# A change to a kernel

A Trainium2 kernel in raw Bass. Each change is traced through the code before it is run; then its result is given, and at the end why.

## The inputs

From the reference program:

~~~python
kernel_name = 'mk_adj_preln_d4_adj_r2_29eb0b'
~~~

The reference program's inputs, by name, type and shape:

~~~text
x: float32 [16, 512, 128]
adj: float32 [512, 512]
L0_gnn_Wg0: float32 [128, 128]
L0_gnn_bg0: float32 [128]
L0_gnn_Wg1: float32 [128, 128]
L0_gnn_bg1: float32 [128]
L0_gnn_Wih: float32 [4, 512, 128]
L0_gnn_Whh: float32 [4, 512, 128]
L0_gnn_bih: float32 [4, 512]
L0_gnn_bhh: float32 [4, 512]
L1_gnn_W: float32 [128, 128]
L1_gnn_a: float32 [256, 1]
L2_gnn_W1: float32 [256, 128]
L2_gnn_b1: float32 [256]
L2_gnn_g1: float32 [256]
L2_gnn_be1: float32 [256]
L2_gnn_W2: float32 [128, 256]
L2_gnn_b2: float32 [128]
L2_gnn_g2: float32 [128]
L2_gnn_be2: float32 [128]
L3_gnn_Wqkv: float32 [128, 384]
L3_gnn_Wo: float32 [128, 128]
~~~

## The kernel

This version passes the check below. Parts that the changes do not touch are left out, as marked.

~~~python
from contextlib import ExitStack
import concourse.bass as bass
from concourse import mybir
F32 = mybir.dt.float32
F32R = mybir.dt.float32r
ALU = mybir.AluOpType
ACT = mybir.ActivationFunctionType
P = 128
NB, T, D = 16, 512, 128
CH = T // P
SKIP = 4
HALVES = 2
# ... lines 13 to 22 left out
class Step:
    def __init__(self, j, slot):
        self.j, self.slot = j, slot
    def has(self, lag):
        return not isinstance(self.j, int) or 0 <= self.j - lag < NB
    def b(self, lag):
        return self.j - lag
    def ring(self, lag, n):
        return (self.slot - lag) % n
    def from_(self, lag, n):
        return not isinstance(self.j, int) or self.j - lag >= n
def pipeline(eng, start, unroll, lags, step, between=lambda j: None, first=0):
# ... lines 35 to 37 left out
    with eng.Fori(0, (NB - start) // unroll) as i:
        for k in range(unroll):
            step(Step(i * unroll + (start + k), start + k))
    for j in range(NB, NB + lags):
        step(Step(j, j))
        between(j)
def program(nc, x, adj, Wg0, bg0, Wg1, bg1, Wih, Whh, bih, bhh, gat_W, gat_a,
            W1, b1, g1, be1, W2, b2, g2, be2, Wqkv, Wo, out):
    ctx = ExitStack()
    with ctx:
# ... lines 48 to 52 left out
        X = sb("x_stream", [P, NB, CH, D])
        A = sb("adj_rows", [P, CH, T])
        Ath = sb("adjT_hi", [P, CH, T], F32R)
        Atl = sb("adjT_lo", [P, CH, T], F32R)
        Ch = sb("col_hi", [P, NB, T], F32R)
        Cl = sb("col_lo", [P, NB, T], F32R)
# ... lines 59 to 63 left out
        lstm_bias = sb("lstm_bias", [P, SKIP, 4])
# ... lines 65 to 93 left out
        bst1 = sb("bn1_stats", [P, HALVES, NB, 6])
        bst2 = sb("bn2_stats", [P, NB, 6])
# ... lines 96 to 103 left out
        SR = sb("scratch_r", [P, 8192], F32R)
        SF = sb("scratch_f", [P, 9728])
        def carve(t, at, *dims):
            n = 1
            for d in dims:
                n *= d
            v = t[:, at:at + n]
            names = "abcd"[:len(dims)]
            if len(dims) > 1:
                v = v.rearrange(f"p ({' '.join(names)}) -> p {' '.join(names)}",
                                **{c: d for c, d in zip(names, dims)})
            return v
        Hh, Hl = carve(SR, 0, 2, CH, D), carve(SR, 1024, 2, CH, D)
        Gh, Gl = carve(SR, 2048, 2, T), carve(SR, 3072, 2, T)
        Zh, Zl = carve(SR, 4096, 2, T), carve(SR, 5120, 2, T)
        Yh, Yl = carve(SR, 6144, 2, CH, D), carve(SR, 7168, 2, CH, D)
        WXh, WXl = carve(SR, 0, SKIP, T), carve(SR, 2048, SKIP, T)
        WHh, WHl = carve(SR, 4096, SKIP - 1, T), carve(SR, 5632, SKIP - 1, T)
        STh = carve(SR, 7168, 2, T)
        STl = sb("state_lo", [P, 2, T], F32R)
        Nh, Nl = carve(SR, 0, 2, CH, D), carve(SR, 1024, 2, CH, D)
        Rh, Rl = carve(SR, 2048, 2, HALVES, T), carve(SR, 4096, 2, HALVES, T)
        N = carve(SF, 0, 4, CH, D)
        T1 = carve(SF, 2048, 2, T)
        T2 = carve(SF, 3072, 2, T)
        wih_rows = carve(SF, 4096, 16, P)
        whh_rows = carve(SF, 6144, 12, P)
        diag_blocks = carve(SF, 7680, CH, P)
        deg_rows = carve(SF, 8192, T)
        dinv_cols = deg_rows
        deg_t = carve(SF, 8704, T)
        dinv_all = deg_t
        loops = carve(SF, 5120, CH, P)
        Th = carve(SF, 3072, CH, T)
        gcn_w32 = carve(SF, 2048, 2, P)
        vec_rows = carve(SF, 2304, P)
        bhh_rows = carve(SF, 2432, P)
        bias_deg = carve(SF, 9216, T)
        stage_w = carve(SF, 1024, 8, P)
        tw = stage_w[:, 0:4, :]
        TG = carve(SF, 0, 2, 4, T)
        CC = carve(SF, 4096, 2, T)
        TC = carve(SF, 5120, 2, T)
# ... lines 147 to 158 stand in the diff
        RZ = carve(SF, 2048, 2, HALVES, T)
        in_adj, in_vec, in_gcn_w, in_small = sem("in_adj"), sem("in_vec"), sem("in_gcn_w"), sem("in_small")
        in_lstm = sem("in_lstm")
        in_x0 = sem("in_x0")
        in_x = [sem(f"in_x_quarter{i}") for i in range(4)]
        in_adj2 = sem("in_adj2")
        consts = sem("consts")
        pool_chain = sem("pool_chain")
        dve_chain = sem("dve_chain")
        diag_ready = sem("diag_ready")
        prep_mm = sem("prep_mm")
        prep_hi = sem("prep_hi")
        prep_done = sem("prep_done")
        deg_ready, dinv_ready, dinv_col = sem("deg_ready"), sem("dinv_ready"), sem("dinv_col")
        ln_stats_done = sem("ln_stats_done")
        ln_sums, ln_square, ln_quarter = sem("ln_sums"), sem("ln_square"), sem("ln_quarter_done")
        ln_dvar, ln_root, ln_rstd = sem("ln_dvar_done"), sem("ln_root_done"), sem("ln_rstd_done")
        ln_scale_ready = sem("ln_scale_ready")
        ln_normed = sem("ln_normed")
        pads = []
        def apart(dve):
            pads.append(len(pads) % 32)
            dve.memset(pad[0:1, pads[-1]:pads[-1] + 1], 0.0)
        def ln_stats(dve, st, lag, nth):
            b, r = st.b(lag), st.ring(lag, 2)
            n = nth * NB + b
            if nth or st.from_(lag, 2):
                dve.wait_ge(ln_sums, n - 1)
            apart(dve)
            for c in range(CH):
                i = dve.bn_stats(stats[:, r, c, :], X[:, bass.ds(b, 1), c, :].rearrange("p o d -> p (o d)"))
            i.then_inc(ln_stats_done, 1)
        def ln_scale(pool, st, lag, nth):
            b, r = st.b(lag), st.ring(lag, 2)
            n = nth * NB + b
# ... lines 194 to 209 left out
            if nth or st.from_(lag, 2):
                pool.wait_ge(ln_normed, n - 1)
# ... lines 212 to 214 left out
        def ln_apply(act, st, lag, nth, ring):
            b, r = st.b(lag), st.ring(lag, 2)
            n = nth * NB + b
            act.wait_ge(ln_scale_ready, n + 1)
            for c in range(CH):
                i = act.activation(N[:, st.ring(lag, ring), c, :],
                                   X[:, bass.ds(b, 1), c, :].rearrange("p o d -> p (o d)"),
                                   ACT.Relu, bias=nbias[:, r, c:c + 1], scale=rstd[:, r, c:c + 1])
            i.then_inc(ln_normed, 1)
# ... lines 224 to 231 left out
        gcn_z, gcn_z_sum, gcn_z_hi, gcn_z_split = sem("gcn_z"), sem("gcn_z_sum"), sem("gcn_z_hi"), sem("gcn_z_split")
# ... lines 233 to 242 left out
        h_full, h_hi, h_split = sem("h_full"), sem("h_hi"), sem("h_split")
# ... lines 244 to 248 left out
        l2_hi, l2_split = sem("l2_h_hi"), sem("l2_h_split")
        l2_agg, l2_agg_hi, l2_agg_split = sem("l2_agg"), sem("l2_agg_hi"), sem("l2_agg_split")
        l2_z, l2_zstats = sem("l2_z"), sem("l2_z_stats")
        bn_chain, bn_var, bn_rs, bn_ready = sem("bn_chain"), sem("bn_var"), sem("bn_rs"), sem("bn_ready")
        l2_z2, l2_relu, l2_r_hi, l2_r_split = sem("l2_z2"), sem("l2_relu"), sem("l2_r_hi"), sem("l2_r_split")
        l2_o, l2_o_hi, l2_o_stats, l2_o_split = sem("l2_o"), sem("l2_o_hi"), sem("l2_o_stats"), sem("l2_o_split")
        causal_ready, mask_ready = sem("causal_ready"), sem("mask_ready")
        out_dma = sem("out_dma")
        block = ctx.enter_context(nc.Block())
        GATES = (0, 2, 1, 3)
        def lstm_units(p):
            nb = {1: 1, 2: 2, 3: 2, 4: 4}[p]
            return nb, T // p, NB // (2 * nb)
        SUB, GAT0 = {1: 0}, {1: 0}
        for _p in range(1, SKIP + 1):
            _r = lstm_units(_p)[2]
            SUB[_p + 1] = SUB[_p] + _r * _p * 2
            GAT0[_p + 1] = GAT0[_p] + _r * 2 * (4 * _p - 1)
        def lstm_walk(p, emit):
            R_ = lstm_units(p)[2]
            emit(0)
            return R_
        def col_view(t, p, r, k, s):
            nb, nw, _ = lstm_units(p)
            v = t[:, bass.ds((r * 2 + k) * nb, nb), 0:nw * p]
            return v.rearrange("q b (w s) -> q b w s", s=p)[:, :, :, s]
        def tile_view(v, p):
            nb, nw, _ = lstm_units(p)
            return v[:, 0:nb * nw].rearrange("q (b w) -> q b w", b=nb)
        def lstm_loop(eng, body):
            for p in range(1, SKIP + 1):
                R_ = lstm_units(p)[2]
                body(p, 0)
                if R_ == 2:
                    body(p, 1)
                else:
                    with eng.Fori(1, R_) as r:
                        body(p, r)
        GROUPS = [("adj", 0), ("adj", 1), ("adj", 2), ("adj", 3), ("vec", 0), ("bg1", 0), ("rowsum", 0),
                  ("colsum", 0), ("diag", 0), ("deg", 0), ("tw", 0), ("dinv", 0), ("bnw", 0), ("fold", 0),
# ... lines 289 to 298 stand in the diff
        def _(sp):
            xv = x.rearrange("b (c p) d -> p b c d", p=P)
            sp.dma_start(X[:, 0, :, :], xv[:, 0, :, :]).then_inc(in_x0, 16)
            sp.dma_start(A[:, :, :], adj.rearrange("(c p) s -> p c s", p=P)).then_inc(in_adj, 16)
            sp.dma_start(gcn_w32[:, 0, :], Wg0).then_inc(in_gcn_w, 16)
            sp.dma_start(gcn_w32[:, 1, :], Wg1).then_inc(in_gcn_w, 16)
            for q in range(4):
                for b in range(max(4 * q, 1), 4 * q + 4):
                    sp.dma_start(X[:, b, :, :], xv[:, b, :, :]).then_inc(in_x[q], 16)
                if q == 0:
                    r = 0
                    for ap, n in ((bih.rearrange("l (g d) -> (l g) d", d=P), 16), (bg0.rearrange("(o d) -> o d", o=1), 1),
                                  (b1.rearrange("(o d) -> o d", o=2), 2), (g1.rearrange("(o d) -> o d", o=2), 2),
                                  (be1.rearrange("(o d) -> o d", o=2), 2), (b2.rearrange("(o d) -> o d", o=1), 1),
                                  (g2.rearrange("(o d) -> o d", o=1), 1), (be2.rearrange("(o d) -> o d", o=1), 1),
                                  (gat_a.rearrange("(k o) u -> k (o u)", k=2), 2)):
                        sp.dma_start(vec_rows[r:r + n, :], ap).then_inc(in_vec, 16)
                        r += n
                    sp.dma_start(bhh_rows[0:16, :], bhh.rearrange("l (g d) -> (l g) d", d=P)).then_inc(in_vec, 16)
                    sp.dma_start(bg1_row[:, :], bg1.rearrange("(o d) -> o d", o=1)).then_inc(in_vec, 16)
                if q == 0:
                    sp.dma_start(gat_w[:, :], gat_W).then_inc(in_small, 16)
                    sp.dma_start(wo32[:, :], Wo).then_inc(in_small, 16)
                    sp.dma_start(stage_w[:, 0, :], gat_W).then_inc(in_small, 16)
                    sp.dma_start(stage_w[:, 4:6, :], W1.rearrange("(h p) d -> p h d", p=P)).then_inc(in_small, 16)
                    sp.dma_start(stage_w[:, 6:8, :], W2.rearrange("o (h d) -> o h d", h=2)).then_inc(in_small, 16)
                    sp.dma_start(stage_w[:, 1:4, :], Wqkv.rearrange("c (k d) -> c k d", k=3)).then_inc(in_small, 16)
            sp.dma_start(wih_rows[:, :, :], Wih.rearrange("l (g p) d -> p (l g) d", p=P)).then_inc(in_lstm, 16)
            sp.dma_start(whh_rows[:, :, :], Whh[1:SKIP].rearrange("l (g p) d -> p (l g) d", p=P)).then_inc(in_lstm, 16)
            sp.wait_ge(gat["final"], NB)
            sp.dma_start(A[:, :, :], adj.rearrange("(c p) s -> p c s", p=P)).then_inc(in_adj2, 16)
            ov = out.rearrange("b (c p) d -> p b c d", p=P)
            with sp.Fori(0, NB) as b:
                sp.wait_ge(att["final"], b + 1)
                sp.dma_start(ov[:, bass.ds(b, 1), :, :], X[:, bass.ds(b, 1), :, :]).then_inc(out_dma, 16)
            sp.wait_ge(out_dma, 16 * NB)
        @block.gpsimd
        def _(pool):
            pool.memset(ones[:, :], 1.0).then_inc(consts, 1)
            pool.memset(neg_half[:, :], -0.5).then_inc(consts, 1)
            pool.memset(d_eps[:, :], D * EPS).then_inc(consts, 1)
            pool.memset(quarter_d[:, :], D / 4).then_inc(consts, 1)
            pool.memset(sqrt_d[:, :], float(D) ** 0.5).then_inc(consts, 1)
            pool.wait_ge(consts, 1)
            pool.affine_select(out=ident[:, :], in_=ones[:, :], compare_op=ALU.is_equal, fill=0.0, base=0,
                               pattern=[[-1, P]], channel_multiplier=1).then_inc(consts, 1)
            pool.wait_ge(consts, 6)
            def gcn_step(st):
                if st.has(0):
                    ln_scale(pool, st, 0, 0)
            pipeline(pool, 2, 2, 0, gcn_step)
            pool.wait_ge(deg_ready, 1)
            pool.tensor_tensor(dinv[:, :], deg[:, :], neg_half[:, :], ALU.pow).then_inc(dinv_ready, 1)
# ... lines 352 to 364 stand in the diff
            pool.tensor_tensor(brs[:, 0:2], bve[:, 0:2], neg_half[:, 0:2], ALU.pow).then_inc(bn_rs, 1)
            pool.wait_ge(in_adj2, 16)
            for c in range(CH):
                blk = A[:, c, c * P:(c + 1) * P]
                pool.affine_select(out=blk, in_=blk, compare_op=ALU.is_ge, fill=NEG, base=0,
                                   pattern=[[-1, P]], channel_multiplier=1).then_inc(causal_ready, 1)
            pool.wait_ge(bn_var, 2)
            pool.tensor_tensor(brs[:, 2:3], bve[:, 2:3], neg_half[:, 0:1], ALU.pow).then_inc(bn_rs, 1)
            def att_step(st):
                if st.has(0):
                    b = st.b(0)
                    if st.from_(0, 1):
                        pool.wait_ge(att["col"], b)
                    pool.tensor_tensor(OS, colb(Ch, b).bitcast(F32), colb(Cl, b).bitcast(F32),
                                       ALU.add).then_inc(att["bn_in"], 1)
                if st.has(1):
                    ln_scale(pool, st, 1, 3)
            pool.wait_ge(l2_o_split, NB)
            pipeline(pool, 4, 2, 1, att_step)
        @block.tensor
        def _(pe):
            pe.wait_ge(consts, 6)
            def transposes4(bk, srcs):
                for i, s in enumerate(srcs):
                    mm = pe.transpose(bank[bk][:, i * P:(i + 1) * P], s, ident[:, :])
                return mm
            def prepare(groups):
# ... lines 392 to 398 stand in the diff
                        pe.transpose(bk[:, 0:NVEC], vec_rows[0:NVEC, :], ident[0:NVEC, 0:NVEC])
                        mm = pe.transpose(bk[:, BHH_COL:BHH_COL + 16], bhh_rows[0:16, :], ident[0:16, 0:16])
                    elif kind == "adj":
                        if c == 0:
                            pe.wait_ge(in_adj, 16)
                        mm = transposes4(BANKS[g], [A[:, t, c * P:(c + 1) * P] for t in range(CH)])
                    elif kind == "rowsum":
                        for c in range(CH):
                            pe.matmul(bk[:, :], ones_r[:, :], Ath[:, c, :], start=(c == 0), stop=False)
                            mm = pe.matmul(bk[:, :], ones_r[:, :], Atl[:, c, :], start=False, stop=(c == CH - 1))
                    elif kind == "colsum":
                        for c in range(CH):
                            mm = pe.matmul(bk[:, :], ones[:, :], A[:, c, :], start=(c == 0), stop=(c == CH - 1))
                    elif kind == "diag":
                        pe.wait_ge(diag_ready, 1)
                        mm = pe.matmul(bk[:, :], ones[:, :], diag_blocks.rearrange("p a b -> p (a b)"),
                                       start=True, stop=True)
                    elif kind == "bg1":
                        mm = pe.matmul(bk[:, 0:P], ones[0:1, :], bg1_row[:, :], start=True, stop=True)
                    elif kind == "tw":
                        pe.wait_ge(in_small, 16 * 6)
                        mm = transposes4(BANKS[g], [stage_w[:, i, :] for i in range(4)])
                    elif kind == "bnw":
                        mm = transposes4(BANKS[g], [stage_w[:, i, :] for i in range(4, 8)])
                    elif kind == "fold":
                        pe.matmul(bk[:, 0:2], tw[:, 0, :], V[:, COL["a"]:COL["a"] + 2], start=True, stop=True)
                        pe.matmul(bk[:, P:2 * P], tw[:, 1, :], tw[:, 2, :], start=True, stop=True)
                        mm = pe.matmul(bk[:, 2 * P:3 * P], tw[:, 3, :], wo32[:, :], start=True, stop=True)
                    elif kind == "deg":
                        mm = transposes4(BANKS[g], [deg_rows[:, c * P:(c + 1) * P] for c in range(CH)])
                    elif kind == "dinv":
                        pe.wait_ge(dinv_col, 1)
                        mm = transposes4(BANKS[g], [dinv_cols[:, c * P:(c + 1) * P] for c in range(CH)])
                    elif kind == "ahat":
# ... lines 433 to 435 left out
                    elif kind == "wih":
# ... lines 437 to 442 left out
            def gcn_step(st):
                if st.has(2):
                    b, r = st.b(2), st.ring(2, 2)
                    pe.wait_ge(gcn_h, b + 1)
                    if st.from_(2, 2):
                        pe.wait_ge(gcn_agg_split, b - 1)
                    for c in range(CH):
                        mm = product(pe, bank[r][:, :], (Hh[:, r, c, :], Hl[:, r, c, :]), (Ath[:, c, :], Atl[:, c, :]),
                                     c == 0, c == CH - 1)
                    mm.then_inc(gcn_agg, 1)
                if st.has(3):
                    b, r = st.b(3), st.ring(3, 2)
                    pe.wait_ge(gcn_agg_split, b + 1)
                    if st.from_(3, 2):
                        pe.wait_ge(gcn_z_sum, b - 1)
                    product(pe, bank[2 + r][:, :], (gcn_wh[:, 0, :], gcn_wl[:, 0, :]),
                            (Gh[:, r, :], Gl[:, r, :])).then_inc(gcn_z, 1)
                if st.has(4):
                    b, r = st.b(4), st.ring(4, 2)
                    pe.wait_ge(gcn_z_split, b + 1)
                    if st.from_(4, 2):
                        pe.wait_ge(gcn_y_sum, b - 1)
                    for c in range(CH):
                        cs = slice(c * P, (c + 1) * P)
                        mm = product(pe, bank[4 + r][:, cs], (Zh[:, r, cs], Zl[:, r, cs]),
                                     (gcn_wh[:, 1, :], gcn_wl[:, 1, :]))
                    mm.then_inc(gcn_y, 1)
                if st.has(5):
                    b, r = st.b(5), st.ring(5, 2)
                    pe.wait_ge(gcn_y_split, b + 1)
                    if st.from_(5, 1):
                        pe.wait_ge(gcn_o_split, b)
                    for c in range(CH):
                        mm = product(pe, bank[6][:, :], (Yh[:, r, c, :], Yl[:, r, c, :]), (Ath[:, c, :], Atl[:, c, :]),
                                     c == 0, c == CH - 1)
                    mm.then_inc(gcn_o, 1)
            pipeline(pe, 6, 2, 5, gcn_step, lambda j: prepare(WITH_GCN.get(j, ())))
            pe.wait_ge(gcn_o_split, NB)
            pe.wait_ge(in_lstm, 32)
            prepare(LSTM_WEIGHTS)
            pe.wait_ge(prep_done, 21)
            def lstm_pair(p, r):
                nb, nw, _ = lstm_units(p)
                if p > 1:
                    per = 2 * (p - 1) * nb // lstm_units(p - 1)[0]
                    pe.wait_ge(h_split, SUB[p - 1] + per * (r + 1))
                for s in range(p):
                    for k in range(2):
                        q = SUB[p] + (r * p + s) * 2 + k
                        if not (p == 1 and isinstance(r, int) and r == 0):
                            pe.wait_ge(all_gates, q - 1)
                        gates = [g for g in GATES if s > 0 or g != 1]
                        xs = (col_view(Ch, p, r, k, s), col_view(Cl, p, r, k, s))
                        for g in gates:
                            o = tile_view(bank[4 * k + g], p)
                            gs = slice(g * P, (g + 1) * P)
                            mm = product(pe, o, (WXh[:, p - 1, gs], WXl[:, p - 1, gs]), xs, True, s == 0)
                            if s == 0:
                                mm.then_inc(gate_mm, 1)
                        if s > 0:
                            pe.wait_ge(h_split, q - 1)
                            hs = (tile_view(STh[:, k, :], p), tile_view(STl[:, k, :], p))
                            for g in gates:
                                o = tile_view(bank[4 * k + g], p)
                                gs = slice(g * P, (g + 1) * P)
                                product(pe, o, (WHh[:, p - 2, gs], WHl[:, p - 2, gs]), hs, False,
                                        True).then_inc(gate_mm, 1)
            lstm_loop(pe, lstm_pair)
            def back_to_rows(st, s):
                b = st.b(0)
                pe.wait_ge(s["col"], b + 1)
                if st.from_(0, 1):
                    pe.wait_ge(s["x_new"], b)
                transposes4(0, [HT[:, c * P:(c + 1) * P] for c in range(CH)]).then_inc(s["t1"], 1)
            def rows_to_col(st, s, nth):
                b, r = st.b(1), st.ring(1, 4)
                pe.wait_ge(ln_normed, nth * NB + b + 1)
                if st.from_(1, 1):
                    pe.wait_ge(s["nt"], b)
                transposes4(1, [N[:, r, c, :] for c in range(CH)]).then_inc(s["t2"], 1)
            def attend(st, s):
# ... lines 524 to 528 left out
                for c in range(CH):
                    t0 = 0 if s is gat else c * P
                    mm = pe.matmul(bank[7][:, t0:T], N[:, r, c, :], PT[:, c, t0:T], start=(c == 0), stop=(c == CH - 1))
# ... lines 532 to 537 left out
            def probs_t(st, s, c, bk):
# ... lines 539 to 542 left out
                elif st.from_(3, 1):
# ... lines 544 to 547 left out
            def gat_step(st):
# ... lines 549 to 563 left out
                if st.has(1):
# ... lines 565 to 568 left out
                    pe.matmul(bank[2 + r][:, :], gat_v2[:, :], NT, start=True, stop=True)
                    if st.has(0):
                        pe.wait_ge(gat["x_new"], b + 2)
                    for c in range(CH):
                        mm = pe.matmul(bank[0][:, c:c + 1], NT[:, c * P:(c + 1) * P], gat_v[:, 0:1],
# ... lines 574 to 577 left out
            def l2_step(st):
                if st.has(2):
# ... lines 580 to 583 left out
                    for c in range(CH):
                        mm = product(pe, bank[r][:, :], (Nh[:, r, c, :], Nl[:, r, c, :]), (Ath[:, c, :], Atl[:, c, :]),
                                     c == 0, c == CH - 1)
                    mm.then_inc(l2_agg, 1)
# ... lines 588 to 596 left out
            def gat_between(j):
                if j == 0:
                    prepare(A_HAT)
                if j == NB + 2:
                    pe.wait_ge(gat["s1"], NB)
                    pe.wait_ge(gat["u"], CH * NB)
                for k in L2_EARLY.get(j, ()):
                    l2_step(Step(k, k))
            pe.wait_ge(all_gates, SUB[SKIP + 1])
            pipeline(pe, 8, 4, 4, gat_step, gat_between)
            pipeline(pe, 6, 2, 3, l2_step, first=6)
            def l2b_step(st):
                if st.has(0):
                    b, r = st.b(0), st.ring(0, 2)
                    if st.from_(0, 2):
                        pe.wait_ge(l2_relu, b - 1)
# ... lines 613 to 616 left out
                if st.has(1):
# ... lines 618 to 621 left out
                    for h in range(HALVES):
                        mm = product(pe, bank[4 + r][:, :], (bn_wh[:, 2 + h, :], bn_wl[:, 2 + h, :]),
                                     (Rh[:, r, h, :], Rl[:, r, h, :]), h == 0, h == HALVES - 1)
                    mm.then_inc(l2_o, 1)
            pe.wait_ge(l2_zstats, NB)
# ... lines 627 to 665 left out
            pe.wait_ge(l2_o_split, NB)
            pipeline(pe, 8, 4, 4, att_step)
        @block.scalar
        def _(act):
            act.wait_ge(consts, 6)
            act.activation(s1x[:, 0:1], ones[:, 0:1], ACT.Tanh)
            act.activation(ones_r[:, :], ones[:, :], ACT.Copy).then_inc(prep_hi, 1)
            act.wait_ge(in_gcn_w, 32)
            act.activation(gcn_wh[:, :, :], gcn_w32[:, :, :], ACT.Copy).then_inc(prep_hi, 1)
            def prepare(groups):
                for g in groups:
                    kind, c = GROUPS[g]
                    bk = bank[BANKS[g]][:, :]
                    if kind in ("adj", "bnw", "wih", "whh"):
                        act.wait_ge(prep_mm, g + 1)
                    if kind == "adj":
                        i = act.activation(Ath[:, c, :], bk, ACT.Copy)
                    elif kind == "bnw":
                        i = act.activation(bn_wh[:, :, :].rearrange("p a b -> p (a b)"), bk, ACT.Copy)
                    elif kind == "wih":
                        i = act.activation(WXh[:, c, :], bk, ACT.Copy, scale=1.0 if c == 0 else 0.5)
                    elif kind == "whh":
                        i = act.activation(WHh[:, c, :], bk, ACT.Copy, scale=0.5)
                    elif kind == "ahat":
                        act.wait_ge(ahat_tmp, c + 1)
                        i = act.activation(Ath[:, c, :], Th[:, c, :], ACT.Copy)
# ... lines 692 to 694 left out
            def gcn_step(st):
# ... lines 696 to 700 left out
                if st.has(2):
# ... lines 702 to 705 left out
                    act.activation(Gh[:, r, :], bank[r][:, :], ACT.Copy).then_inc(gcn_agg_hi, 1)
                if st.has(3):
                    b, r = st.b(3), st.ring(3, 2)
                    act.wait_ge(gcn_z_sum, b + 1)
# ... lines 710 to 712 left out
                if st.has(4):
# ... lines 714 to 717 left out
                    act.activation(Yh[:, r, :, :].rearrange("p a b -> p (a b)"), T2[:, r, :],
                                   ACT.Copy).then_inc(gcn_y_hi, 1)
# ... lines 720 to 724 left out
            act.wait_ge(gcn_o_split, NB)
            prepare(LSTM_WEIGHTS)
            def lstm_pair(p, r):
                def gates(s, k):
                    q = SUB[p] + (r * p + s) * 2 + k
                    order = [g for g in GATES if s > 0 or g != 1]
                    base = GAT0[p] + r * 2 * (4 * p - 1) + (k * 3 if s == 0 else 6 + (s - 1) * 8 + k * 4)
                    if not (p == 1 and isinstance(r, int) and r == 0):
# ... lines 733 to 740 left out
                def tanh_c(s, k):
                    q = SUB[p] + (r * p + s) * 2 + k
# ... lines 743 to 745 left out
                for s in range(p):
                    for k in range(2):
# ... lines 748 to 750 left out
                        elif k == 1:
# ... lines 752 to 754 left out
            def pt_copy(st, lag, c, s, bk):
# ... lines 756 to 760 left out
                act.activation(PT[:, 0:n, c * P:(c + 1) * P],
                               bank[bk][:, 0:n * P].rearrange("p (a b) -> p a b", b=P), ACT.Copy).then_inc(s["pt_act"], 1)
            def exp_row(st, lag, c, s):
                b, r = st.b(lag), st.ring(lag, 2)
                w = T if s is gat else (c + 1) * P
# ... lines 766 to 773 left out
            def attended(st, lag, s):
# ... lines 775 to 778 left out
                act.activation(AG, bank[7][:, :], ACT.Copy).then_inc(s["ag"], 1)
            def gat_step(st):
                def relu_part(c):
                    b = st.b(2)
                    if c == 0:
                        act.wait_ge(gat["s1_8"], b + 1)
                    act.wait_ge(gat["u"], 4 * b + c + 1)
                    if c >= 1 or st.from_(2, 1):
                        act.wait_ge(gat["v"], 4 * b + c)
                    act.activation(bank[6][:, :], U[:, st.ring(2, 2), c, :], ACT.Relu, bias=s1x[:, c:c + 1],
                                   scale=1.0 - SLOPE).then_inc(gat["relu"], 1)
                for c in range(CH):
                    if st.has(3):
                        exp_row(st, 3, c, gat)
                        if c == 3:
                            pt_copy(st, 3, 2, gat, 4)
                    if st.has(2):
                        relu_part(c)
                    if st.has(4) and c == 2:
                        attended(st, 4, gat)
                    if st.has(3) and c == 2:
                        pt_copy(st, 3, 0, gat, 4)
                    if st.has(1) and c == 0:
                        b = st.b(1)
                        act.wait_ge(gat["t2"], b + 1)
                        if st.from_(1, 1):
                            act.wait_ge(gat["proj"], b)
                        act.activation(NT, bank[1][:, :], ACT.Copy).then_inc(gat["nt"], 1)
                if st.has(0):
                    if st.from_(0, 4):
                        act.wait_ge(gat["ag_mm"], st.b(0) - 3)
                    ln_apply(act, st, 0, 1, 4)
            def l2_step(st):
                if st.has(1):
# ... lines 813 to 818 stand in the diff
                    act.activation(colb(Ch, b), bank[r][:, :], ACT.Copy).then_inc(l2_agg_hi, 1)
            def gat_between(j):
                if j == 0:
                    prepare(A_HAT)
                for k in L2_EARLY.get(j, ()):
                    if k == 1:
                        act.wait_ge(gat["ag_mm"], NB - 2)
                    l2_step(Step(k, k))
            act.wait_ge(h_split, SUB[SKIP + 1])
            pipeline(act, 8, 4, 4, gat_step, gat_between)
            pipeline(act, 6, 2, 3, l2_step, first=6)
            def l2b_step(st):
                if st.has(0):
                    b, r = st.b(0), st.ring(0, 2)
                    act.wait_ge(l2_z2, b + 1)
                    if st.from_(0, 2):
                        act.wait_ge(l2_r_split, b - 1)
                    for h in range(HALVES):
# ... lines 837 to 842 stand in the diff
                    act.activation(colb(Ch, b), bank[4 + r][:, :], ACT.Copy).then_inc(l2_o_hi, 1)
            act.wait_ge(bn_ready, 1)
            pipeline(act, 4, 2, 1, l2b_step)
            def att_step(st):
                if st.has(4):
                    for c in range(3):
                        exp_row(st, 4, c, att)
                if st.has(2):
                    b, r = st.b(2), st.ring(2, 2)
                    act.wait_ge(att["t2"], b + 1)
                    if st.from_(2, 2):
                        act.wait_ge(att["sc"], 4 * b - 4)
                    act.activation(NTh[:, r, :], bank[1][:, :], ACT.Copy).then_inc(att["nt_hi"], 1)
                if st.has(5):
                    attended(st, 5, att)
                if st.has(4):
                    pt_copy(st, 4, 0, att, 5)
                    exp_row(st, 4, 3, att)
                if st.has(2):
                    b, r = st.b(2), st.ring(2, 2)
                    act.wait_ge(att["proj"], b + 1)
                    act.activation(QTh[:, r, :], bank[2][:, :], ACT.Copy).then_inc(att["qt_hi"], 1)
                if st.has(0):
                    b = st.b(0)
                    act.wait_ge(att["bn_in"], b + 1)
                    if st.from_(0, 1):
                        act.wait_ge(att["t1"], b)
                    act.activation(HT, OS, ACT.Identity, bias=bbi[:, 2:3], scale=bsc[:, 2:3]).then_inc(att["col"], 1)
                if st.has(4):
                    pt_copy(st, 4, 2, att, 5)
                if st.has(1):
                    if st.from_(1, 4):
                        act.wait_ge(att["ag_mm"], st.b(1) - 3)
                    ln_apply(act, st, 1, 3, 4)
            act.wait_ge(l2_o_split, NB)
            act.activation(w_qkh, w_qk[:, :], ACT.Copy).then_inc(att["w_hi"], 1)
# ... lines 879 to 881 left out
        def _(dve):
# ... lines 883 to 904 left out
            def prepare(groups):
                for g in groups:
                    kind, c = GROUPS[g]
                    bk = bank[BANKS[g]][:, :]
                    if kind not in ("adj", "bnw", "wih", "whh"):
                        dve.wait_ge(prep_mm, g + 1)
                    if kind == "vec":
# ... lines 912 to 918 left out
                    elif kind == "adj":
                        i = split_lo(Atl[:, c, :], bk, Ath[:, c, :])
                    elif kind == "rowsum":
                        then(dve.tensor_copy(deg_rows, bk))
                        i = dve.tensor_scalar(bias_deg, deg_rows, V[:, COL["bg0"]:COL["bg0"] + 1], None, ALU.mult)
                    elif kind == "colsum":
                        i = dve.tensor_tensor(deg_t, bk, deg_rows, ALU.add)
                    elif kind == "diag":
# ... lines 927 to 929 left out
                    elif kind == "bg1":
                        i = dve.tensor_copy(bg1_all[:, :], bk[:, 0:P])
                    elif kind == "tw":
                        i = dve.tensor_copy(tw.rearrange("p a b -> p (a b)"), bk)
                    elif kind == "bnw":
                        i = split_lo(bn_wl[:, :, :].rearrange("p a b -> p (a b)"), bk,
                                     bn_wh[:, :, :].rearrange("p a b -> p (a b)"))
                    elif kind == "fold":
# ... lines 938 to 941 left out
                    elif kind == "deg":
                        dve.tensor_copy(deg[:, :], bk.rearrange("p (c q) -> p c q", q=P)[:, :, 0]).then_inc(deg_ready, 1)
                        i = dve.tensor_copy(s1[:, 0:1], ones[:, 0:1])
                    elif kind == "dinv":
                        i = dve.tensor_copy(dinv_all, bk)
                    elif kind == "ahat":
# ... lines 948 to 950 left out
                    elif kind == "wih":
# ... lines 952 to 960 left out
            def gcn_step(st):
                if st.has(0):
                    b, r = st.b(0), st.ring(0, 2)
                    if isinstance(st.j, int) and st.j == 0:
                        dve.wait_ge(in_x0, 16)
                    elif isinstance(st.j, int):
# ... lines 967 to 971 left out
                if st.has(1):
                    b, r = st.b(1), st.ring(1, 2)
                    dve.wait_ge(ln_normed, b + 1)
                    if st.from_(1, 2):
                        dve.wait_ge(gcn_agg, b - 1)
                    dve.tensor_copy(Hh[:, r, :, :], N[:, r, :, :]).then_inc(gcn_hh, 1)
                    dve.wait_ge(gcn_hh, b + 1)
                    dve.tensor_tensor(Hl[:, r, :, :], N[:, r, :, :], Hh[:, r, :, :].bitcast(F32),
# ... lines 980 to 985 left out
                if st.has(3):
                    b, r = st.b(3), st.ring(3, 2)
                    dve.wait_ge(gcn_z, b + 1)
                    dve.tensor_tensor(T1[:, r, :], bank[2 + r][:, :], bias_deg, ALU.add).then_inc(gcn_z_sum, 1)
# ... lines 990 to 1013 left out
            def gcn_between(j):
# ... lines 1015 to 1017 left out
                if j == NB + 2:
                    inverse_roots()
            pipeline(dve, 6, 2, 5, gcn_step, gcn_between)
            prepare(LSTM_WEIGHTS)
            def lstm_pair(p, r):
                def cell(s, k):
                    q = SUB[p] + (r * p + s) * 2 + k
# ... lines 1025 to 1038 left out
                def h_out(s, k):
                    q = SUB[p] + (r * p + s) * 2 + k
# ... lines 1041 to 1053 left out
                    dve.tensor_tensor(dl, hf, dh.bitcast(F32), ALU.subtract).then_inc(h_split, 1)
                for s in range(p):
                    for k in range(2):
# ... lines 1057 to 1059 left out
                        elif k == 1:
# ... lines 1061 to 1063 left out
            for p in range(1, SKIP + 1):
# ... lines 1065 to 1119 left out
                    v_row(1)
                if st.has(0):
                    dve.wait_ge(gat["x_new"], st.b(0) + 1)
                    ln_stats(dve, st, 0, 1)
                if st.has(2):
                    apart(dve)
                    u_row(3)
                    v_row(2)
                if st.has(3):
                    pt_copy(st, 1, gat, 4)
                if st.has(4):
                    add_out(st, gat)
                if st.has(2):
                    v_row(3)
                    b, r = st.b(2), st.ring(2, 2)
                    dve.wait_ge(gat["u"], 4 * b + 4)
                    dve.tensor_tensor(e_top[:, :], top[:, :], s1[:, :], ALU.add).then_inc(gat["e_top"], 1)
                    dve.wait_ge(gat["e_top"], b + 1)
                    dve.scalar_tensor_tensor(out=l_top[:, :], in0=e_top[:, :], scalar=SLOPE, in1=e_top[:, :],
                                             op0=ALU.mult, op1=ALU.max).then_inc(gat["l_top"], 1)
                    dve.wait_ge(gat["l_top"], b + 1)
                    dve.scalar_tensor_tensor(out=soft_b[:, r, :], in0=s1[:, :], scalar=SLOPE, in1=l_top[:, :],
                                             op0=ALU.mult, op1=ALU.subtract).then_inc(gat["bias"], 1)
                if st.has(3):
                    pt_copy(st, 3, gat, 4)
            dve.wait_ge(h_split, SUB[SKIP + 1])
            for c in range(CH):
                i = dve.tensor_tensor(loops[:, c, :], A[:, c, c * P:(c + 1) * P], ident[:, :], ALU.add)
            i.then_inc(diag_ready, 1)
            def l2_step(st):
                if st.has(0):
                    if isinstance(st.j, int) and st.j < NB:
                        dve.wait_ge(gat["final"], st.j + 1)
# ... lines 1153 to 1162 stand in the diff
                if st.has(2):
                    b, r = st.b(2), st.ring(2, 2)
                    dve.wait_ge(l2_agg_hi, b + 1)
                    dve.tensor_tensor(colb(Cl, b), bank[r][:, :], colb(Ch, b).bitcast(F32),
                                      ALU.subtract).then_inc(l2_agg_split, 1)
                if st.has(3):
                    b, r = st.b(3), st.ring(3, 2)
                    dve.wait_ge(l2_z, b + 1)
                    apart(dve)
                    for h in range(HALVES):
                        i = dve.bn_stats(bst1[:, h, bass.ds(b, 1), :].rearrange("p o s -> p (o s)"),
                                         bank[2 + 2 * r + h][:, :])
                    i.then_inc(l2_zstats, 1)
            def gat_between(j):
                if j == 0:
                    prepare(A_HAT)
                if j == 1:
                    for g in A_HAT:
                        c = GROUPS[g][1]
                        split_lo(Atl[:, c, :], Th[:, c, :], Ath[:, c, :]).then_inc(prep_done, 1)
                    dve.tensor_scalar(A[:, :, :], A[:, :, :], 0.0, NEG, ALU.is_equal,
                                      ALU.mult).then_inc(mask_ready, 1)
                    dve.wait_ge(mask_ready, 1)
                for k in L2_EARLY.get(j, ()):
                    l2_step(Step(k, k))
            pipeline(dve, 8, 4, 4, gat_step, gat_between)
            dve.wait_ge(gat["final"], NB)
            pipeline(dve, 6, 2, 3, l2_step, first=6)
            def bn_params(lo, hi_, gain, beta, bias, k):
                w = slice(lo, hi_)
                then(dve.tensor_scalar(bve[:, w], bmv[:, w, 1], 1.0, EPS, ALU.mult, ALU.add))
                then(dve.tensor_tensor(bmb[:, w], bmv[:, w, 0], bias, ALU.add))
                dve.tensor_tensor(bsh[:, w], bias, bmb[:, w], ALU.subtract).then_inc(bn_var, 1)
                dve.wait_ge(bn_var, k)
                dve.wait_ge(bn_rs, k)
                then(dve.tensor_tensor(bsc[:, w], brs[:, w], gain, ALU.mult))
                then(dve.tensor_tensor(bms[:, w], bsh[:, w], bsc[:, w], ALU.mult))
                dve.tensor_tensor(bbi[:, w], bms[:, w], beta, ALU.add).then_inc(bn_ready, 1)
            dve.wait_ge(l2_zstats, NB)
            for h in range(HALVES):
                then(dve.bn_aggr(bmv[:, h, :], bst1[:, h, :, :].rearrange("p b s -> p (b s)")))
            bn_params(0, 2, V[:, COL["g1"]:COL["g1"] + 2], V[:, COL["be1"]:COL["be1"] + 2],
                      V[:, COL["b1"]:COL["b1"] + 2], 1)
# ... lines 1206 to 1215 stand in the diff
                if st.has(1):
                    b, r = st.b(1), st.ring(1, 2)
                    dve.wait_ge(l2_o_hi, b + 1)
                    apart(dve)
                    dve.bn_stats(bst2[:, bass.ds(b, 1), :].rearrange("p o s -> p (o s)"),
                                 bank[4 + r][:, :]).then_inc(l2_o_stats, 1)
                    dve.tensor_tensor(colb(Cl, b), bank[4 + r][:, :], colb(Ch, b).bitcast(F32),
                                      ALU.subtract).then_inc(l2_o_split, 1)
            pipeline(dve, 4, 2, 1, l2b_step)
            dve.wait_ge(l2_o_stats, NB)
            then(dve.bn_aggr(bmv[:, 2, :], bst2[:, :, :].rearrange("p b s -> p (b s)")))
            bn_params(2, 3, V[:, COL["g2"]:COL["g2"] + 1], V[:, COL["be2"]:COL["be2"] + 1],
                      V[:, COL["b2"]:COL["b2"] + 1], 2)
            def att_step(st):
                def u_row(c):
                    b, r = st.b(2), st.ring(2, 2)
                    w = (c + 1) * P
                    dve.wait_ge(att["sc"], 4 * b + c + 1)
                    if c == 0 and st.from_(2, 2):
                        dve.wait_ge(att["pt_mm"], 4 * b - 4)
                    if c == 0 and st.from_(2, 1):
                        dve.wait_ge(att["bias"], b)
                    apart(dve)
                    dve.tensor_tensor_reduce(U[:, r, c, 0:w], bank[3 + c % 2][:, 0:w], A[:, c, 0:w], 1.0, NEG,
                                             ALU.add, ALU.max, top[:, c:c + 1]).then_inc(att["u"], 1)
                def low(dst, bk, high):
                    return dve.tensor_tensor(dst, bank[bk][:, :], high.bitcast(F32), ALU.subtract)
                if st.has(0):
                    b = st.b(0)
                    dve.wait_ge(att["t1"], b + 1)
                    dve.tensor_tensor(xb(b), bank[0][:, :], xb(b), ALU.add).then_inc(att["x_new"], 1)
                    dve.wait_ge(att["x_new"], b + 1)
# ... lines 1248 to 1281 left out
def kernel(**inputs):
# ... lines 1283 to 1287 left out
    for name in INPUTS:
        a = np.ascontiguousarray(inputs[name])
        arrays[f"in_{name}"] = a
        args.append(nc.dram_tensor(f"in_{name}", a.shape, mybir.dt.from_np(a.dtype), kind="ExternalInput").ap())
    args.append(nc.dram_tensor("out_x", (NB, T, D), F32, kind="ExternalOutput").ap())
# ... lines 1293 to 1295 left out
~~~

## The check

Each version is built for the chip and then run in the instruction-level simulator with its race detector on. The run must end, and the outputs must be finite and agree with the reference within bounds. A version can fail by a data race, a semaphore race, a deadlock, NaN or inf, wrong values, a read of memory that it has not written, or a refusal by the build. The simulator fills memory that was never written with NaN and refuses most reads of bytes that still belong to an earlier tile. The race detector takes semaphore waits and drains, with what follows from them, as order. Queue order serves between TensorE's matmuls and transposes, except in the row-tile case below; on another engine it does not order a compute instruction's write after an earlier compute instruction's read, whatever the distance. It also counts as data races, when nothing orders them, two engines on one PSUM bank and 32-partition quadrant, reads included; two matmuls from different row tiles of one tiling mode into one bank and quadrant; and two Pool instructions in which different Q7 cores both read or both write the same 16 partitions, the cores being counted from each operand's start partition. A wait on an engine's compute instruction covers its earlier compute instructions. Most reads of SBUF or PSUM bytes last written under another tensor's name are refused, padding included.

## Change 1, to the kernel above

~~~diff
--- before.py
+++ after.py
@@ -147,12 +147,12 @@
         HF = carve(SF, 6144, 2, T)
         TA = carve(SF, 7168, T)
         TB = carve(SF, 7680, T)
-        HT = carve(SF, 2048, T)
+        HT = carve(SF, 9216, T)
         AG = carve(SF, 2560, T)
         U = carve(SF, 3072, 2, CH, T)
         PT = carve(SF, 7168, CH, T)
-        NT = carve(SF, 9216, T)
-        OS = carve(SF, 9216, T)
+        NT = carve(SF, 2048, T)
+        OS = carve(SF, 2048, T)
         NTh, NTl = carve(SR, 0, 2, T), carve(SR, 1024, 2, T)
         QTh, QTl = carve(SR, 2048, 2, T), carve(SR, 3072, 2, T)
         w_qkh, w_qkl = carve(SR, 4096, P), carve(SR, 4224, P)
@@ -289,10 +289,11 @@
                   ("wih", 0), ("wih", 1), ("wih", 2), ("wih", 3), ("whh", 0), ("whh", 1), ("whh", 2),
                   ("ahat", 0), ("ahat", 1), ("ahat", 2), ("ahat", 3)]
         BANKS = [3, 4, 5, 6, 7, 7, 7] + [7] * 7 + [0, 1, 2, 3, 4, 5, 6] + [4, 5, 6, 7]
+        WIH = range(14, 18)
         BEFORE_GCN, FIRST_STEPS, AFTER = range(0, 4), {2: range(4, 7)}, {
-            NB: range(7, 8), NB + 1: range(8, 9), NB + 2: range(9, 11), NB + 3: range(11, 13), NB + 4: range(13, 14)}
+            NB: range(7, 8), NB + 1: range(8, 9), NB + 2: range(9, 11), NB + 3: range(11, 18)}
         WITH_GCN = {**FIRST_STEPS, **AFTER}
-        LSTM_WEIGHTS = range(14, 21)
+        LSTM_WEIGHTS = range(18, 21)
         L2_EARLY = {NB: range(0, 1), NB + 1: range(1, 2), NB + 2: range(2, 4), NB + 3: range(4, 6)}
         A_HAT = range(21, 25)
         @block.sync
@@ -352,13 +353,15 @@
             def gat_step(st):
                 if st.has(0):
                     b = st.b(0)
+                    if isinstance(b, int) and b == 1:
+                        pool.wait_ge(h_split, SUB[SKIP + 1])
                     if st.from_(0, 1):
                         pool.wait_ge(gat["t1"], b)
                     pool.tensor_tensor(HT, colb(Ch, b).bitcast(F32), colb(Cl, b).bitcast(F32),
                                        ALU.add).then_inc(gat["col"], 1)
                 if st.has(1):
                     ln_scale(pool, st, 1, 1)
-            pool.wait_ge(h_split, SUB[SKIP + 1])
+            pool.wait_ge(h_split, SUB[SKIP] + 2 * SKIP)
             pipeline(pool, 4, 2, 1, gat_step)
             pipeline(pool, 2, 2, 0, lambda st: ln_scale(pool, st, 0, 2))
             pool.wait_ge(bn_var, 1)
@@ -392,7 +395,10 @@
                 for g in groups:
                     kind, c = GROUPS[g]
                     bk = bank[BANKS[g]]
-                    if g >= 4 and g not in LSTM_WEIGHTS:
+                    if kind == "wih":
+                        if c == 0:
+                            pe.wait_ge(gcn_z_sum, NB)
+                    elif g >= 4 and g not in LSTM_WEIGHTS:
                         pe.wait_ge(prep_done, g if BANKS[g - 1] == BANKS[g] else g - c)
                     if kind == "vec":
                         pe.wait_ge(in_vec, 16 * 11)
@@ -813,6 +819,11 @@
                     if st.from_(1, 2):
                         act.wait_ge(l2_split, st.b(1) - 1)
                     ln_apply(act, st, 1, 2, 2)
+                    b, r = st.b(1), st.ring(1, 2)
+                    act.wait_ge(ln_normed, 2 * NB + b + 1)
+                    if st.from_(1, 2):
+                        act.wait_ge(l2_agg, b - 1)
+                    act.activation(Nh[:, r, :, :], N[:, r, :, :], ACT.Copy).then_inc(l2_hi, 1)
                 if st.has(2):
                     b, r = st.b(2), st.ring(2, 2)
                     act.wait_ge(l2_agg, b + 1)
@@ -837,6 +848,10 @@
                         i = act.activation(RZ[:, r, h, :], bank[2 * r + h][:, :], ACT.Relu, bias=bbi[:, h:h + 1],
                                            scale=bsc[:, h:h + 1])
                     i.then_inc(l2_relu, 1)
+                    act.wait_ge(l2_relu, b + 1)
+                    if st.from_(0, 2):
+                        act.wait_ge(l2_o, b - 1)
+                    act.activation(Rh[:, r, :, :], RZ[:, r, :, :], ACT.Copy).then_inc(l2_r_hi, 1)
                 if st.has(1):
                     b, r = st.b(1), st.ring(1, 2)
                     act.wait_ge(l2_o, b + 1)
@@ -1153,10 +1168,8 @@
                     ln_stats(dve, st, 0, 2)
                 if st.has(1):
                     b, r = st.b(1), st.ring(1, 2)
-                    dve.wait_ge(ln_normed, 2 * NB + b + 1)
                     if st.from_(1, 2):
                         dve.wait_ge(l2_agg, b - 1)
-                    dve.tensor_copy(Nh[:, r, :, :], N[:, r, :, :]).then_inc(l2_hi, 1)
                     dve.wait_ge(l2_hi, b + 1)
                     dve.tensor_tensor(Nl[:, r, :, :], N[:, r, :, :], Nh[:, r, :, :].bitcast(F32),
                                       ALU.subtract).then_inc(l2_split, 1)
@@ -1206,10 +1219,8 @@
             def l2b_step(st):
                 if st.has(0):
                     b, r = st.b(0), st.ring(0, 2)
-                    dve.wait_ge(l2_relu, b + 1)
                     if st.from_(0, 2):
                         dve.wait_ge(l2_o, b - 1)
-                    dve.tensor_copy(Rh[:, r, :, :], RZ[:, r, :, :]).then_inc(l2_r_hi, 1)
                     dve.wait_ge(l2_r_hi, b + 1)
                     dve.tensor_tensor(Rl[:, r, :, :], RZ[:, r, :, :], Rh[:, r, :, :].bitcast(F32),
                                       ALU.subtract).then_inc(l2_r_split, 1)
~~~

### Trace

1. Hunks in order.
- Carves: `HT` moves from SF 2048 to 9216. `NT` and `OS` move from 9216 to 2048.
- Groups: 13 (`fold`) and 14–17 (`wih`) now run in the `NB + 3` between-step. `LSTM_WEIGHTS` shrinks to 18–20.
- Pool `gat_step`: the entry wait drops to `SUB[SKIP] + 2 * SKIP`, and the full `h_split` wait moves to b == 1.
- PE `prepare`: `wih` with c == 0 waits `gcn_z_sum` >= NB.
- ACT `l2_step` and `l2b_step`: they take over the copies into `Nh` and `Rh`, with `l2_hi` and `l2_r_hi`.
- DVE: loses those two copies and its waits on `ln_normed` and `l2_relu`.

2. Carves, `HT` at SF 9216..9728. Earlier tenant: `bias_deg`, read by DVE into `T1` with `gcn_z_sum`. `PT` is 7168..9216 and `deg_t` 8704..9216, both ending below it. LSTM tenants: `TG` 0..4096, `CC` to 5120, `TC` to 6144, `HF` to 7168, `TA`/`TB` to 8192. So 9216 is idle during the LSTM. Pool's first `HT` write follows an `h_split` count from DVE, which is later on that engine than every `bias_deg` read. Closed.

3. `NT` at 2048..2560 overlaps `TG`, `T1` and `RZ`. ACT writes `NT` only after `act.wait_ge(h_split, SUB[SKIP + 1])`, so `TG` is finished. `N` ends at 2048 and `AG` starts at 2560. `RZ` is written after `bn_ready`, which follows `l2_zstats` >= NB, hence PE products issued after its `NT` reads. `OS` is written by Pool after `pool.wait_ge(l2_o_split, NB)`, by when DVE's reads of `RZ` are over, and ACT's too, through `l2_r_hi`. The moved `HT` in attention is written by ACT after the GAT transposes. No overlap is left open.

4. Pool's earlier entry. For p = 4: nb = 4, R_ = 16/8 = 2. Pair r = 0 has 4 × 2 = 8 sub-steps and covers batches 0..3 (k = 0) and 4..7 (k = 1). `SUB[4] + 8` is therefore the end of r = 0, and `dl` carries `.then_inc(h_split, 1)`. The code's own inter-layer wait uses `h_split` this way for `Ch`/`Cl`. Pool at j = 0 reads b = 0 only; DVE's r = 1 writes batches 8..15. At j = 1 it waits the full count before anything else, and `ln_scale` for b = 0 comes after that. PE reads `HT` after `gat["col"]`. Ordered.

5. `Nh` on ACT. For b = 0 (j = 1): `ln_apply` raises `ln_normed` to 33, and `act.wait_ge(ln_normed, 2 * NB + b + 1)` waits 33. That gives the same-engine read-after-write the wait it needs. For b = 2 (j = 3): it waits `l2_agg` >= 1, which ACT's own has(2) at j = 2 already waited for. For b = 15 (j = 16): `l2_agg` >= 14, waited at j = 15. No cycle arises.
Does a later `ln_apply` overwrite `N` while ACT's copy still reads it? `act.wait_ge(l2_split, st.b(1) - 1)` follows DVE's split, which waited `l2_hi`, which is that copy's completion. DVE's own read of `N` is covered by `l2_hi`, later on ACT than the `ln_normed` instruction. Slices are [P, CH, D] on both sides, and ACT writes F32R elsewhere.

6. `Rh` on ACT. b = 0: `l2_relu` >= 1 on itself, no `l2_o` wait. b = 2: `l2_o` >= 1, already met at step 1 or 2 by PE's product for b = 0; ACT step 1 has(1) waits the same value. b = 15: `l2_o` >= 14, waited by ACT step 14. DVE waits `l2_r_hi`, which covers the relu writes. `RZ` reuse is guarded by `l2_r_split` >= b − 1. Clean.

7. Groups, banks. Numbering: deg 9, tw 10, dinv 11, bnw 12, fold 13, wih 14..17 on banks 0..3, whh 18..20 on banks 4..6. In PE step j = 19 only has(4) (b = 15) and has(5) (b = 14) run, on banks 5 and 6. Banks 0 and 1 were last filled at j = 16 and j = 17 and read before `gcn_agg_split` reached 16, which PE waited for at j = 18. Banks 2 and 3 are read by DVE with `gcn_z_sum`; `pe.wait_ge(gcn_z_sum, NB)` covers b = 15. `fold` waits `prep_done` >= 13, since bank 7 precedes it.

8. Groups, destinations. `WXh` is SR 0..2048, over `Hh`/`Hl`; `WXl` is 2048..4096, over `Gh`/`Gl`. PE's last reads are `gcn_agg` at j = 17 and `gcn_z` at j = 18. ACT copies after `prep_mm` >= 15, counted by later PE work, so both are over. `Zh` and `Yh` start at 4096 and 6144, untouched.

9. Groups, source. Who writes what the `wih` transposes read? `sp.dma_start(wih_rows[:, :, :], Wih...).then_inc(in_lstm, 16)`, then `whh_rows` on the same semaphore. The only printed wait is `pe.wait_ge(in_lstm, 32)`, standing after `pipeline(pe, 6, 2, 5, gcn_step, ...)` and after `pe.wait_ge(gcn_o_split, NB)`. Before the change it preceded every `wih` transpose. Now groups 14..17 run inside that pipeline's between call at j = 19, before the wait is reached.
The new branch under `kind == "wih"` waits only on `gcn_z_sum`, a DVE count unrelated to this DMA.

10. Could another chain cover it? The GCN waits on `in_x` quarters and `in_x0`, other DMAs of the same queue. The Trainium skill's page "DMA: Bandwidth & Descriptors" says that DMAs on one queue are not ordered in completion, and that only the full completion count shows that the data has landed. So `in_x[3]` reaching its count says nothing of `wih_rows`. The body of the PE `wih` branch (lines 437–442) is left out; the outer wait placed right before `prepare(LSTM_WEIGHTS)` suggests that it holds none, but that is not shown.

11. What shows? The DMA is issued near the start and the transposes come after nineteen GCN steps, so the bytes have most likely landed: values stay right and nothing unwritten is read. What remains is a DMA write to SF 4096..6144 and a PE read of it with no semaphore between them.

12. Weighing: carves, Pool entry, the moved copies and the bank reuse all close. The `wih_rows` read ahead of `in_lstm` does not, on any schedule, unless an unseen line waits for it. Forecast: the race detector reports a data race between the `Wih` load and PE's transposes.

Verdict before the run: it fails with a data race (chance of passing: 13 in 100).

### Result

The version failed with a data race.

~~~text
RaceCondition: Single-core race (core 0)
READ(scratch_f) without proper synchronization with prior op WRITE(scratch_f) that updates in_lstm to 16, but this READ only waited on in_lstm >= 0.
Prior Instruction I-88 :  SP DMACopy out=[dt.float32@scratch_f_set+4096:[[9728, 128], [128, 16], [1, 128]]] in=[dt.float32@in_L0_gnn_Wih_set:[[512, 32], [16384, 16], [1, 512]]] queue=qSPDynamicHW mode=Copy oob_is_err=True cce_op=AluOpType.bypass single_packet=False dst_dge_shape=(262144, 4, 512, 16, 1048576, 32, 0, 1) ant_dge_precooked=False  update:S[in_lstm]+=16
Current Instruction I-1101 :  PE Matmult wait:S[gcn_z_sum]>=16 out=[dt.float32@bank0_set:[[512, 128], [1, 128]]] in=[dt.float32@ident_set:[[128, 128], [1, 128]], dt.float32@scratch_f_set+4096:[[9728, 128], [1, 128]]] start_tensor_calc=True stop_tensor_calc=True is_transpose=True tile_size=(128, 128) tile_position=(0, 0) 
~~~

## Trying a fix

Step 9 found it. I-88 is the `Wih` load into SF from 4096 (`in_lstm` to 16); I-1101 is group 14's first transpose, behind only `gcn_z_sum` >= 16. Group 14 must wait for 32: both weight loads share `in_lstm`, so 16 may mix their increments.

~~~diff
--- before.py
+++ after.py
@@ -398,4 +398,5 @@
                     if kind == "wih":
                         if c == 0:
+                            pe.wait_ge(in_lstm, 32)
                             pe.wait_ge(gcn_z_sum, NB)
                     elif g >= 4 and g not in LSTM_WEIGHTS:
~~~

The wait stands ahead of group 14's first transpose, and PE issues groups 15 to 17 later, so all reads of `wih_rows` follow both loads. SP issues those loads before its first semaphore wait, so 32 is always reached and no cycle arises. The old wait before `LSTM_WEIGHTS` stays, harmlessly. The remaining risk is a second fault that the first hid, in the left-out `prepare` bodies or the moved carves; the traced orders make that unlikely. Chance of passing: 88 in 100.

The patched version passed the check.

The pass confirms that the race is gone and that 32 is reached; the patched version was not run on a chip. The patch cures the fault and keeps the early groups. It delays group 14 until the `Whh` load, sharing `in_lstm`, has landed too. The later `pe.wait_ge(in_lstm, 32)` is now redundant. No other place needs mending. The moved carves and copies passed only together, so no hunk is proven alone.

## Why change 1 failed

The rule is in the check: waits and drains, with what follows from them, give order. In the passing kernel all four `wih` groups stood behind `pe.wait_ge(in_lstm, 32)` in PE program order.

On a chip the read is just as unordered: the Trainium skill's DMA page says only the full completion count shows that the data has landed. If the load were late, the transposes would take whatever those bytes held before; whether it ever is late was not tried.

The trace in hindsight. The forecast was right. Step 9 decided it, and its claims hold: the `in_lstm` wait is the only printed one, and it preceded every `wih` transpose before the change. Step 10 named the doubt, the left-out body of the `wih` branch; the message's "in_lstm >= 0" settles that no such wait had been passed by the first transpose.

Step 7's "read before `gcn_agg_split` reached 16" is consistent with the patched version's pass. Step 11's estimate that the bytes have most likely landed is a guess, not run. Steps 2 to 6 lean partly on left-out lines of the LSTM, GAT and `l2` code; the patched version keeps all those edits. Step 11's "nineteen GCN steps" is a miscount: the between-call at j = 19 comes after the step calls j = 0 to 19, which are twenty; nothing rests on it.

To carry over. When work is moved ahead of a point in an engine's program, list the waits that stood between its old and new places and check that each one it relied on, here the DMA completion wait, moved with it or that another wait at the new place gives the same order.
